# Decoder layer: chunked gated delta-rule attention, normalisation, context attention, rank-routed feed-forward

A Trainium2 kernel in raw Bass, and a series of changes to it. Each change is traced through the code, then its result is given.

The kernel runs in three stages, setup, attention and tail, each with one instruction stream per engine and explicit semaphores. Attention walks NS = 64 steps, HK heads times NC chunks, as a software pipeline: in iteration r the engines finish the state work of step r, solve the triangular system of step r + 1 and project step r + 2. The sync engine moves blocks between M8, M_units, Mt, N16, T16, Tc, Ut and U by DMA, each DMA adding 16 to a semaphore. The tensor engine writes eight fixed PSUM banks, the vector and scalar engines drain them, and gpsimd does small SBUF work such as low-part splits and powers. Order across engines comes from cumulative counts, most of which, such as `144 * s + 80`, grow by a fixed amount per step.

## The inputs

The reference program's inputs, by name, type and shape:

~~~text
x: float32 [4, 512, 512]
ctx_2048: float32 [4, 512, 512]
L0_attn_conv_w: float32 [8192, 1, 4]
L0_attn_w_qkv: float32 [512, 8192]
L0_attn_w_z: float32 [512, 4096]
L0_attn_w_b: float32 [512, 32]
L0_attn_w_a: float32 [512, 32]
L0_attn_w_out: float32 [4096, 512]
L0_attn_dt_bias: float32 [32]
L0_attn_A_log: float32 [32]
L0_attn_norm_w: float32 [128]
L0_xattn_w: float32 [512]
L0_xattn_u: float32 [512]
L0_ffn_A: float32 [64, 16, 512]
L0_ffn_B: float32 [64, 512, 16]
L0_ffn_W: float32 [512, 512]
L0_ffn_bias: float32 [512]
~~~

## The kernel

This version passes the check below. Parts that the changes do not touch are left out, as marked.

~~~python
from contextlib import ExitStack
import numpy as np
import concourse.bass as bass
from concourse import mybir
F32 = mybir.dt.float32
F32R = mybir.dt.float32r
ALU = mybir.AluOpType
ACT = mybir.ActivationFunctionType
AXX = mybir.AxisListType.X
B, S, D = 4, 512, 512
HV, HK, DH = 32, 16, 128
HJ = HV // HK
C = 128
NC = S // C
KT = D // 128
TAPS = 4
NT = B * NC
NA, NR, TOPK = 64, 16, 4
AR = NA * NR
Q = 32
NS = HK * NC
DIAG = 16 * 128 + 16
UNIT = 8 * DIAG
STEPS = 18
EPS_NORM, EPS_LN = 1e-6, 1e-5
PAIRS = (("hi", "hi"), ("hi", "lo"), ("lo", "hi"))
TERMS = [(k, a, b) for k in range(KT) for a, b in PAIRS]
SETUP_SEMS = """d_first d_in d_w d_scratch xs_hi xs_lo zeroed rows_in exs w_plus ln gates cums betas tokens w_hi w_lo""".split()
ATTENTION_SEMS = """d_x d_w d_conv d_decay d_ends d_wout d_acc d_ends_out d_M d_N d_T d_Tc
    w_hi w_lo proj halo xb y save tap silu z z_read
    E kq_turned K_read squares n2 r2 nk cf cfl gram M P v_turned Vn
    base Tc Uc X Xc Y T64 Y4_read XF xf UF U_done
    KS R QS O_state TR Dl De PD O_sum og SD S_first S_next ss f ron on on_turned onT_hi onT_lo wout_hi wout_lo out_proj acc ln_stats ln_rstd ln_x""".split()
TAIL_SEMS = """d_wkv d_raw0 d_raw1 d_tables d_ctx0 d_ctx1 d_ctx2 d_ctx3 d_out0 d_out1 fills
    nw ones tpos bias_hi bias_lo cols a diag w_hi w_lo stats1 rstd1 xn1
    kk E2 c r ev q p den rden rv num y
    by_token res stats2 rstd2 x2 turned2 x2hi x2lo
    arrows sq vec n2 m8 i8 idx pick mask chosen v zz
    zT_in zT base product stats3 rstd3 yn""".split()
def decoder_kernel(nc, a, out):
    with ExitStack() as ctx:
        t, names = {}, []
        def sb(scope, name, *shape, dtype=F32):
            full = f"{name}_{len(names)}"
            names.append(full)
            t[name] = scope.enter_context(nc.sbuf_tensor(full, list(shape), dtype))
            return t[name]
        def sems(scope, wanted):
            return {n: scope.enter_context(nc.semaphore(f"{n}_{len(names)}")) for n in wanted}
        dram = lambda name, shape: nc.dram_tensor(name, shape, F32, kind="Internal").ap()
# ... lines 51 to 53 left out
        banks = [ctx.enter_context(nc.psum_tensor(f"bank{i}", [128, 512], F32)) for i in range(8)]
# ... lines 55 to 113 left out
def setup(nc, a, t, banks, scratch, on):
# ... lines 115 to 119 left out
        def load(dst, src, sem):
            sp.dma_start(dst, src).then_inc(on[sem], 16)
        def save(c):
            for part in ("hi", "lo"):
                sp.wait_ge(on[f"xs_{part}"], c + 1)
                sp.dma_start(scratch[f"x_{part}"][c], split(part, c).rearrange("p k b t -> p (k b t)").bitcast(F32)).then_inc(on["d_scratch"], 16)
# ... lines 126 to 161 left out
    def tensor(pe):
        pe.wait_ge(on["d_first"], 16 * (4 + 2 * B))
        pe.wait_ge(on["zeroed"], 4)
        for bank, name in ((0, "wa"), (1, "wb")):
            for b in range(B):
                for k in range(KT):
                    mm = pe.matmul(banks[bank][:], lhsT=t[name][:, k, (3 - b) * HV:(7 - b) * HV], rhs=t["xT"][:, :, k, b, :],
                                   start=b + k == 0, stop=b + k == B + KT - 2)
            mm.then_inc(on["rows_in"], 1)
        for bank, name, sem in ((2, "cum", "cums"), (3, "beta", "betas")):
            pe.wait_ge(on[sem], 1)
            for c in range(NC):
                mm = pe.transpose(banks[bank][:, c * C:(c + 1) * C], t[name][:, c * C:(c + 1) * C], t["eye4"][:, 0, :])
            mm.then_inc(on["tokens"], 1)
    def scalar(act):
        act.wait_ge(on["d_first"], 16 * (4 + 2 * B))
        for c in range(NC):
            act.activation(split("hi", c), t["xT"][:, c], ACT.Copy).then_inc(on["xs_hi"], 1)
        act.activation(negA[:], negA[:], ACT.Exp).then_inc(on["exs"], 1)
        act.wait_ge(on["d_w"], 16 * KT)
        for j in range(6):
            act.activation(t["w_hi"][:, :, j], t["w_raw"][:, :, j], ACT.Copy).then_inc(on["w_hi"], 1)
        act.wait_ge(on["rows_in"], 1)
        act.activation(yrow[:], banks[0][:], ACT.Identity, bias=t["dt"][:]).then_inc(on["exs"], 1)
# ... lines 186 to 200 left out
    def vector(dve):
        def low(c):
            dve.wait_ge(on["xs_hi"], c + 1)
            dve.tensor_tensor(split("lo", c), t["xT"][:, c], split("hi", c), ALU.subtract).then_inc(on["xs_lo"], 1)
        for c in range(NC):
            low(c)
# ... lines 207 to 242 left out
def attention(nc, a, t, banks, scratch, on):
# ... lines 244 to 278 left out
    def sync(sp):
        def fetch_w(h):
            if h > 1:
                sp.wait_ge(on["w_lo"], 6 * (h - 1))
            sp.wait_ge(on["wout_lo"], HJ * h)
            for k in range(KT):
                sp.dma_start(t["w_raw"][:, k], a["w_proj"][h, :, k]).then_inc(on["d_w"], 16)
        def fetch_wout(h):
            if h:
                sp.wait_ge(on["w_lo"], 6 * h)
            for j in range(HJ):
                sp.dma_start(wout_raw[:, j], a["w_out"][h, :, j]).then_inc(on["d_wout"], 16)
        for r in range(-3, NS):
            s, p, n = r + 1, r + 2, r + 3
            if r == -3:
                for b in range(B):
                    sp.dma_start(scratch["ends"].rearrange("h (c b) -> h c b", b=B)[:, :, b], t["ends"][b * HV:(b + 1) * HV],
                                 allow_slow_non_contiguous=True).then_inc(on["d_ends_out"], 16)
            if 0 <= s < NS and s % NC == 0:
                fetch_wout(s // NC)
            if 0 <= p < NS and p % NC == 0:
                if p:
                    sp.wait_ge(on["tap"], 12 * p)
                sp.dma_start(t["convw"][:], a["conv_w"][p // NC]).then_inc(on["d_conv"], 16)
            if 0 <= s < NS:
                for half in range(2):
                    sp.wait_ge(on["M"], 2 * s + half + 1)
                    sp.dma_start(M_units[:, 4 * half:4 * half + 4], M8[:, 4 * half:4 * half + 4]).then_inc(on["d_M"], 16)
                sp.wait_ge(on["d_M"], 160 * s + 32)
                for h in range(2):
                    sp.dma_start(N16[32 * h:32 * h + 32, 0:256].rearrange("p (s t) -> p s t", t=16), M_diagonal(h)).then_inc(on["d_N"], 16)
                if s:
                    sp.wait_ge(on["XF"], s)
                for q in range(4):
                    own = slice(0, 64) if q < 2 else slice(64, 128)
                    sp.dma_start(Mt[rows(3 - q), :, own], M_units[rows(q), 4:8, own]).then_inc(on["d_M"], 16)
                for q in range(2):
                    for k in (2, 3):
                        sp.dma_start(Mt[rows(3 - q), :, rows(5 - k)], M_units[rows(q), 4:8, rows(k)]).then_inc(on["d_M"], 16)
            if 0 <= p < NS:
                if p:
                    sp.wait_ge(on["P"], 2 * p)
                sp.dma_start(t["E"][:].rearrange("p j b s -> p j (b s)"),
                             decay_rows[p % NC, p // NC].partition_broadcast(128)).then_inc(on["d_decay"], 16)
            if 0 <= s < NS:
                sp.wait_ge(on["base"], STEPS * (s + 1))
                for h in range(2):
                    sp.dma_start(T_diagonal(h), T16[32 * h:32 * h + 32, 0:256].rearrange("p (t s) -> p t s", s=16)).then_inc(on["d_T"], 16)
                sp.wait_ge(on["d_T"], 32 * (s + 1))
                if s:
                    sp.wait_ge(on["d_Tc"], 144 * s)
                sp.dma_start(Tc[:, 0:4], T_blocks[:, 0:4]).then_inc(on["d_Tc"], 16)
                for q in range(4):
                    sp.dma_start(Tc[rows(3 - q), 4:8], T_blocks[rows(q), 4:8]).then_inc(on["d_Tc"], 16)
            if 0 <= p < NS:
                if p >= 2:
                    sp.wait_ge(on["S_first"], 2 * ((p - 2) // NC + 1))
                    if scaled(p - 1):
                        sp.wait_ge(on["S_next"], 2 * scaled(p - 1))
                if p == 0:
                    sp.dma_start(t["acc"][:], a["x"].rearrange("b (c p) d -> p b c d", p=128)).then_inc(on["d_acc"], 16)
                    sp.wait_ge(on["d_ends_out"], 16 * B)
                sp.dma_start(two("ends", p)[:], ends_rows[p % NC, p // NC].partition_broadcast(128)).then_inc(on["d_ends"], 16)
            if 0 < n < NS:
                sp.wait_ge(on["z"], 2 * n)
                for part in ("hi", "lo"):
                    sp.dma_start(t[f"x_{part}"][:].rearrange("p k b t -> p (k b t)").bitcast(F32), scratch[f"x_{part}"][n % NC]).then_inc(on["d_x"], 16)
            if 0 <= r and n + 1 < NS and (n + 1) % NC == 0:
                fetch_w((n + 1) // NC)
            if 0 <= s < NS:
                sp.wait_ge(on["U_done"], s + 1)
                if s:
                    sp.wait_ge(on["TR"], 2 * s)
                for q in range(4):
                    sp.dma_start(t["U"][rows(q), 4:8], Ut[rows(3 - q)]).then_inc(on["d_Tc"], 16)
        sp.wait_ge(on["d_ends"], 16 * NS)
    def tensor(pe):
        def turn_kq(s):
            for k in range(2):
                if k == 0:
                    if s:
                        pe.wait_ge(on["xf"], s)
                    pe.wait_ge(on["silu"], 4 * s + 2)
                elif s:
                    pe.wait_ge(on["U_done"], s)
                for b in range(B):
                    mm = pe.transpose(solve_bank(k)[:, b * C:(b + 1) * C], two("kq", s)[:, b, k, :], eye)
                mm.then_inc(on["kq_turned"], 1)
        def gram(s):
            kq = two("kq", s)
            for half in range(2):
                b4 = solve_bank(half)[:].rearrange("p (b k s) -> p b k s", b=2, k=2)
                pe.wait_ge(on["squares"], 2 * s + half + 1)
                for i in range(2):
                    b = 2 * half + i
                    mm = pe.matmul(b4[:, i], lhsT=kq[:, b, 0, :], rhs=kq[:, b], start=True, stop=True)
                mm.then_inc(on["gram"], 1)
        def by_token(s):
            for j in range(HJ):
                pe.wait_ge(on["P"], 2 * s + j + 1)
                pe.wait_ge(on["silu"], 4 * s + 3 + j)
                for b in range(B):
                    mm = pe.transpose(solve_bank(j)[:, b * C:(b + 1) * C], t["conv"][:, HJ + j, b * C:(b + 1) * C], eye)
                mm.then_inc(on["v_turned"], 1)
        def x_part(s, n):
            x8 = blocks8(solve_bank(0))
            if n == 0:
                pe.wait_ge(on["d_M"], 160 * (s + 1))
                pe.wait_ge(on["d_Tc"], 144 * s + 80)
                pe.wait_ge(on["Vn"], 2 * s + 1)
                for u in range(8):
                    for q in range(4):
                        here = at(u, q)
                        mm = pe.matmul(x8[here, u], lhsT=M_at(u, here, rows(q)), rhs=Tc[here, u, :], start=True, stop=True)
            else:
                pe.wait_ge(on["Tc"], s + 1)
                for i in range(4):
                    for u in (i, i + 4):
                        for q in (0, 2):
                            here = at(u, q)
                            mm = pe.matmul(x8[at(u, q + 1), u], lhsT=M_at(u, here, rows(q + 1)), rhs=Tc[here, u, :], start=True, stop=True)
            mm.then_inc(on["X"], 1)
        def y_part(s, n):
            y8 = blocks8(solve_bank(1))
            pe.wait_ge(on["Xc"], 2 * s + n + 1)
            pe.wait_ge(on["Uc"], 2 * s + n + 1)
            if n == 0:
                pe.wait_ge(on["Vn"], 2 * s + 2)
                for u in range(8):
                    for q in range(4):
                        mm = pe.matmul(y8[rows(q), u], lhsT=Uc[rows(q), u, :], rhs=Xc[rows(q), u, :], start=True, stop=True)
            else:
                for i in range(4):
                    for u in (i, i + 4):
                        for q in (1, 3):
                            here = at(u, q)
                            mm = pe.matmul(y8[here, u], lhsT=Uc[here, u, :], rhs=Xc[here, u, :], start=True, stop=True)
            mm.then_inc(on["Y"], 1)
        def join_a(s):
            x64 = by_pair(solve_bank(0))
            pe.wait_ge(on["T64"], s + 1)
            for i in range(4):
                pe.matmul(x64[hi, i], lhsT=M8[lo, i, hi], rhs=T64[lo, i, :], start=True, stop=True)
                mm = pe.matmul(x64[lo, i], lhsT=Mt[hi, i, hi], rhs=T64[hi, i, :], start=True, stop=True)
            mm.then_inc(on["XF"], 1)
        def join_b(s):
            u64, U = by_pair(solve_bank(1)), t["U"]
            pe.wait_ge(on["xf"], s + 1)
            pe.wait_ge(on["Y4_read"], s + 1)
            for i in range(4):
                pe.matmul(u64[lo, i], lhsT=xf[hi, i, :], rhs=U[hi, i, hi], start=True, stop=True)
                mm = pe.matmul(u64[hi, i], lhsT=xf[lo, i, :], rhs=Ut[lo, i, hi], start=True, stop=True)
            mm.then_inc(on["UF"], 1)
        def read(s):
            if s % NC == 0:
                return
            kq = two("kq", s)
            for half in range(2):
# ... lines 437 to 446 left out
            for half in range(2):
                pe.wait_ge(on["acc"], 4 * (s - 1) + half + 3)
                for i in range(2):
                    b = 2 * half + i
                    mm = pe.matmul(banks[6 + half][:, i * 256:(i + 1) * 256], lhsT=kq[:, b, 1, :], rhs=St[:, b], start=True, stop=True)
                mm.then_inc(on["QS"], 1)
        def delta(s):
            rhs, U = R if s % NC else two("Vn", s), t["U"]
            for half in range(2):
                if s % NC:
                    pe.wait_ge(on["R"], 2 * later(s) + half + 1)
                else:
                    if s:
                        pe.wait_ge(on["acc"], 4 * (s - 1) + half + 1)
                    pe.wait_ge(on["Vn"], 2 * s + 2)
                pe.wait_ge(on["U_done"], s + 1)
                if half:
                    pe.wait_ge(on["d_Tc"], 144 * (s + 1))
                for i in range(4):
                    u = 4 * half + i
                    mm = pe.matmul(banks[4 + half][:, i * C:(i + 1) * C], lhsT=U[:, u, :], rhs=rhs[:, u // HJ, u % HJ], start=True, stop=True)
                mm.then_inc(on["TR"], 1)
        def output(s):
            P = two("P", s)
            for half in range(2):
                if s % NC:
                    pe.wait_ge(on["O_state"], 2 * later(s) + half + 1)
# ... lines 474 to 491 left out
        def turn(s, j):
            pe.wait_ge(on["og"], 2 * s + j + 1)
            pe.wait_ge(on["on"], 2 * s + j + 1)
            for b in range(B):
                mm = pe.transpose(banks[6 + j][:, b * C:(b + 1) * C], R[:, b, j], eye)
            mm.then_inc(on["on_turned"], 1)
        def out(s, b, j):
            if b < 2 and j == 0:
# ... lines 500 to 503 left out
                else:
                    pe.wait_ge(on["Dl"], 2 * s + b + 1)
            pe.wait_ge(on["onT_lo"], 2 * s + (2 if b >= 2 else j + 1))
            pe.wait_ge(on["wout_lo"], HJ * (s // NC) + j + 1)
            for i, (p, q) in enumerate(PAIRS):
# ... lines 509 to 512 left out
        def project(s, j):
            if j >= 2:
                pe.wait_ge(on["y"], 4 * s + j - 1)
            elif s:
                pe.wait_ge(on["z_read"], 2 * (s - 1) + j + 1)
            if j == 0 and s:
                pe.wait_ge(on["d_x"], 32 * s)
            if s >= NC:
                pe.wait_ge(on["w_lo"], 6 * (s // NC - 1) + j + 1)
            for i, (k, p, q) in enumerate(TERMS):
                mm = pe.matmul(banks[j % 2][:].rearrange("p (b t) -> p b t", b=B), lhsT=t[f"w_{p}"][:, k, j, :], rhs=t[f"x_{q}"][:, k],
                               start=i == 0, stop=i == len(TERMS) - 1)
            mm.then_inc(on["proj"], 1)
        def gate(s, b, terms=range(len(TERMS))):
            half, i = divmod(b, 2)
            if i == 0:
                pe.wait_ge(on["y"], 4 * s + 3 + half)
            if b == 0 and s >= NC:
                pe.wait_ge(on["w_lo"], 6 * (s // NC))
            for n in terms:
                k, p, q = TERMS[n]
                mm = pe.matmul(banks[half][:, i * 256:(i + 1) * 256], lhsT=t[f"x_{p}"][:, k, b, :], rhs=t[f"w_{q}"][:, k, 4:6, :],
                               start=n == 0, stop=n == len(TERMS) - 1)
            if i == 1 and n == len(TERMS) - 1:
                mm.then_inc(on["z"], 1)
        for r in range(-2, NS):
# ... lines 539 to 551 left out
            if solve:
                by_token(r + 1)
            if ahead:
                project(r + 2, 1)
            if state:
                output(r)
                update(r)
            if ahead:
                project(r + 2, 2)
                project(r + 2, 3)
                gate(r + 2, 0)
                gate(r + 2, 1)
                gate(r + 2, 2)
            if solve:
                x_part(r + 1, 0)
            if ahead:
                gate(r + 2, 3, range(0, 6))
            if state:
                turn(r, 0)
            if solve:
                y_part(r + 1, 0)
            if ahead:
                gate(r + 2, 3, range(6, 12))
            if state:
                turn(r, 1)
# ... lines 577 to 596 left out
    def scalar(act):
        def lengths_kq(s):
            K = two("K", s)
            for k in range(2):
                bank = solve_bank(k)
                act.wait_ge(on["kq_turned"], 2 * s + k + 1)
                if k == 0:
                    if grows(s):
                        if s >= 2 and grown(s - 1):
                            act.wait_ge(on["SD"], 2 * grown(s - 1))
                        act.activation(K[:].rearrange("p b d -> p (b d)"), bank[:], ACT.Copy).then_inc(on["K_read"], 1)
                    if s:
                        act.wait_ge(on["n2"], s)
# ... lines 610 to 614 left out
        def by_token(s):
            for j in range(HJ):
                act.wait_ge(on["v_turned"], 2 * s + j + 1)
                act.wait_ge(on["nk"], s + 1)
                if s >= 2:
                    act.wait_ge(on["TR"], 2 * (s - 2) + 2)
                for b in range(B):
                    op = act.activation(two("Vn", s)[:, b, j], solve_bank(j)[:, b * C:(b + 1) * C], ACT.Copy, scale=nk(s)[:, b:b + 1])
                op.then_inc(on["Vn"], 1)
        def place(s):
            act.wait_ge(on["Uc"], 2 * s + 2)
            if s:
                act.wait_ge(on["d_Tc"], 144 * s)
            for q in range(4):
                act.activation(Ut[rows(3 - q), :, rows(q)], Uc[rows(3 - q), 4:8], ACT.Copy)
        def join_a(s):
            act.wait_ge(on["XF"], s + 1)
            if s:
                act.wait_ge(on["UF"], s)
            act.activation(xf[:], by_pair(solve_bank(0)), ACT.Copy, scale=-1.0).then_inc(on["xf"], 1)
        def join_b(s):
            act.wait_ge(on["UF"], s + 1)
            act.activation(t["U"][lo, 0:4, hi], by_pair(solve_bank(1))[lo], ACT.Copy)
            act.activation(Ut[hi, :, hi], by_pair(solve_bank(1))[hi], ACT.Copy).then_inc(on["U_done"], 1)
        def read(s):
            if s % NC == 0:
# ... lines 641 to 649 left out
        def delta(s):
            for half in range(2):
                act.wait_ge(on["TR"], 2 * s + half + 1)
                act.wait_ge(on["cf"], s + 1)
                if s:
# ... lines 655 to 668 left out
        def update(s):
            if s % NC:
                return
            for half in range(2):
# ... lines 673 to 675 left out
                act.activation(St[:, 2 * half:2 * half + 2].rearrange("p b j d -> p (b j d)"), banks[4 + half][:],
                               ACT.Copy).then_inc(on["S_first"], 1)
        def lengths(s):
            act.wait_ge(on["SD"], 2 * grown(s + 1))
# ... lines 680 to 686 left out
        def normed(s):
            act.wait_ge(on["ron"], s + 1)
            act.wait_ge(on["TR"], 2 * s + 2)
            if s:
                act.wait_ge(on["on_turned"], 2 * s)
# ... lines 692 to 702 left out
        def split_wout(h, j):
            if h:
                act.wait_ge(on["out_proj"], 4 * NC * h)
            act.wait_ge(on["d_wout"], 16 * HJ * (h + 1))
            act.activation(t["wout_hi"][:, j], wout_raw[:, j], ACT.Copy).then_inc(on["wout_hi"], 1)
        def norm1(c):
            act.wait_ge(on["ln_rstd"], 2 * c + 2)
            for b in range(B):
                st, row = t["ln"][:, c, b], t["acc"][:, b, c]
                act.activation(row, row, ACT.Identity, bias=st[:, 11:12], scale=st[:, 9:10]).then_inc(on["ln_x"], 1)
        def project(s, j):
            bank = banks[j % 2]
            xb, y = t["xb"][:, j], t["conv"][:, j]
            act.wait_ge(on["proj"], 4 * s + j + 1)
            act.wait_ge(on["halo"], 4 * s + j + 1)
            act.activation(xb[:, :, TAPS - 1:], bank[:].rearrange("p (b t) -> p b t", b=B), ACT.Copy).then_inc(on["xb"], 1)
            act.wait_ge(on["d_conv"], 16 * (s // NC + 1))
            if s and j < 2:
                act.wait_ge(on["silu"], 4 * s + j - 3)
            elif s:
                act.wait_ge(on["v_turned"], 2 * (s - 1) + j - 1)
            act.activation(y, bank[:], ACT.Copy, scale=t["convw"][:, j, TAPS - 1:]).then_inc(on["y"], 1)
        def silu(s, j):
            kq, y3 = two("kq", s), t["conv"][:, j].rearrange("p (b t) -> p b t", b=B)
# ... lines 727 to 735 left out
            act.activation(dst, y3, ACT.Silu).then_inc(on["silu"], 1)
        def gate(s, half):
            act.wait_ge(on["z"], 2 * s + half + 1)
            if s >= 2:
                act.wait_ge(on["og"], 2 * (s - 2) + 2)
            act.activation(two("sz", s)[:, 2 * half:2 * half + 2].rearrange("p b j d -> p (b j d)"), banks[half][:],
                           ACT.Silu).then_inc(on["z_read"], 1)
        def split(s, j):
            if s and s % NC == 0:
                if j < 4:
                    act.wait_ge(on["proj"], 4 * (s - 1) + j + 1)
                else:
                    act.wait_ge(on["z"], 2 * s)
                act.wait_ge(on["d_w"], 16 * KT * (s // NC))
                act.activation(t["w_hi"][:, :, j], t["w_raw"][:, :, j], ACT.Copy).then_inc(on["w_hi"], 1)
        for r in range(-3, NS):
            state, solve, ahead, fresh = r >= 0, 0 <= r + 1 < NS, 0 <= r + 2 < NS, r + 3 < NS
# ... lines 753 to 809 left out
    def vector(dve):
        def decays(s):
            dve.wait_ge(on["d_decay"], 16 * (s + 1))
            for j in range(HJ):
                dve.tensor_tensor_scan(t["E"][:, j].rearrange("p b s -> p (b s)"), t["E"][:, j].rearrange("p b s -> p (b s)"),
                                       t["eye4"][:].rearrange("p b s -> p (b s)"), 0.0, ALU.mult, ALU.add).then_inc(on["E"], 1)
# ... lines 816 to 827 left out
        def gram(s):
# ... lines 829 to 841 left out
            for half in range(2):
                b4 = solve_bank(half)[:].rearrange("p (b k s) -> p b k s", b=2, k=2)
                dve.wait_ge(on["gram"], 2 * s + half + 1)
                if half == 0:
                    dve.wait_ge(on["cf"], s + 1)
                    if s:
                        dve.wait_ge(on["XF"], s)
                for i in range(2):
                    b = 2 * half + i
# ... lines 851 to 861 left out
        def base(s):
            done = lambda n: dve.wait_ge(on["base"], STEPS * s + n)
            N2, T2, N4, T4 = diagonal(N16, 2), diagonal(T16, 2), diagonal(N16, 4), diagonal(T16, 4)
            pairs = lambda n: prods[:, 8 * n:8 * n + 8].rearrange("p (b i) -> p b i", i=2)
            dve.wait_ge(on["d_N"], 32 * (s + 1))
            dve.tensor_scalar(T2[:, :, 1, 0], N2[:, :, 0, 1], -1.0, None, ALU.mult).then_inc(on["base"], 1)
            dve.tensor_scalar(T4[:, :, 2:4, 1], N4[:, :, 1, 2:4], -1.0, None, ALU.mult).then_inc(on["base"], 1)
            done(1)
            dve.scalar_tensor_tensor(out=pairs(0), in0=N4[:, :, 1, 2:4], scalar=-1.0, in1=T4[:, :, 1, 0].unsqueeze(2).broadcast_to([64, 4, 2]),
                                     op0=ALU.mult, op1=ALU.mult).then_inc(on["base"], 1)
            done(3)
            dve.scalar_tensor_tensor(out=T4[:, :, 2:4, 0], in0=N4[:, :, 0, 2:4], scalar=-1.0, in1=pairs(0),
                                     op0=ALU.mult, op1=ALU.add).then_inc(on["base"], 1)
            done(4)
            dve.tensor_tensor(pairs(1), T4[:, :, 2, 0:2], T4[:, :, 3, 2].unsqueeze(2).broadcast_to([64, 4, 2]), ALU.mult).then_inc(on["base"], 1)
            done(5)
            dve.tensor_tensor(T4[:, :, 3, 0:2], T4[:, :, 3, 0:2], pairs(1), ALU.add).then_inc(on["base"], 1)
            for m, first in ((4, 6), (8, 14)):
                count = 8 // m
# ... lines 881 to 884 left out
                W = lambda b: W16[:, b * m * m:(b + 1) * m * m].rearrange("p (i j) -> p i j", i=m)
                for b in range(count):
                    done(first)
                    dve.tensor_tensor(terms(b), wide(N2m[:, b, up, down].rearrange("p k i -> p i k"), 2),
                                      wide(T2m[:, b, up, up].rearrange("p k j -> p j k"), 1), ALU.mult).then_inc(on["base"], 1)
                for b in range(count):
                    done(first + b + 1)
                    dve.tensor_reduce(W(b), terms(b), AXX, ALU.add, negate=True).then_inc(on["base"], 1)
                for b in range(count):
                    done(first + count + b + 1)
                    dve.tensor_tensor(terms(b), wide(T2m[:, b, down, down], 2), wide(W(b).rearrange("p k j -> p j k"), 1),
                                      ALU.mult).then_inc(on["base"], 1)
                for b in range(count):
                    done(first + 2 * count + b + 1)
                    dve.tensor_reduce(T2m[:, b, down, up], terms(b), AXX, ALU.add).then_inc(on["base"], 1)
        def turn_T(s, n):
            if n == 0:
                dve.wait_ge(on["d_Tc"], 144 * s + 80)
                if s:
                    dve.wait_ge(on["xf"], s)
            else:
                dve.wait_ge(on["Tc"], s + 1)
            dve.transpose(Uc[:], Tc[:]).then_inc(on["Uc"], 1)
        def x_part(s, n):
            x8 = blocks8(solve_bank(0))
            dve.wait_ge(on["X"], 2 * s + n + 1)
            if n == 0:
                op = dve.tensor_tensor(Xc[:], x8, below, ALU.mult)
            else:
                op = dve.tensor_scalar(Xc[:], x8, -1.0, None, ALU.mult)
            op.then_inc(on["Xc"], 1)
        def y_part(s, n):
            y8, U = blocks8(solve_bank(1)), t["U"]
            if n == 0:
                dve.wait_ge(on["Y"], 2 * s + 1)
                dve.wait_ge(on["Uc"], 2 * s + 1)
                dve.tensor_tensor(Tc[:], Tc[:], y8, ALU.add).then_inc(on["Tc"], 1)
                return
            dve.wait_ge(on["Tc"], s + 1)
            if s:
                dve.wait_ge(on["XF"], s)
            for q in range(4):
                dve.tensor_copy(T64[rows(q), :, q % 2 * Q:q % 2 * Q + Q], Tc[rows(q), q // 2 * 4:q // 2 * 4 + 4])
            dve.wait_ge(on["Y"], 2 * s + 2)
            dve.tensor_copy(T64[rows(1), :, 0:Q], y8[rows(1), 0:4])
            dve.tensor_copy(T64[rows(2), :, Q:2 * Q], y8[rows(2), 4:8]).then_inc(on["T64"], 1)
            dve.wait_ge(on["Uc"], 2 * s + 2)
            if s:
                dve.wait_ge(on["TR"], 2 * s)
                dve.wait_ge(on["d_Tc"], 144 * s)
            for q in range(4):
                dve.tensor_copy(U[rows(q), 0:4, rows(q)], Uc[rows(q), 0:4])
            for q in (0, 2):
                dve.transpose(U[rows(q), 0:4, rows(q + 1)], y8[rows(q + 1), 0:4])
                op = dve.transpose(Ut[rows(3 - q), :, rows(q + 1)], y8[rows(2 - q), 4:8])
            op.then_inc(on["Y4_read"], 1)
        def output(s):
            for half in range(2):
                o2 = O[:, 2 * half:2 * half + 2].rearrange("p b j d -> p (b j d)")
# ... lines 944 to 957 left out
        def update(s):
            if s % NC == 0 or not grows(s):
                return
            for half in range(2):
                dve.wait_ge(on["SD"], 2 * grown(s) + half + 1)
                dve.wait_ge(on["QS"], 2 * (later(s) + 1))
                dve.wait_ge(on["d_ends"], 16 * (s + 1))
                for i in range(4):
                    b, j = divmod(4 * half + i, HJ)
# ... lines 967 to 969 left out
        def factors(s):
            f, r2q = t["f"], r2(s)[:, 4:8].unsqueeze(2).broadcast_to([128, B, HJ])
            dve.wait_ge(on["ss"], 2 * s + 2)
            dve.wait_ge(on["r2"], s + 1)
            if s:
                dve.wait_ge(on["ron"], s)
            dve.tensor_tensor(by2(f[:]), by2(t["ss"][:]), r2q, ALU.mult).then_inc(on["f"], 1)
            dve.wait_ge(on["f"], 4 * s + 1)
            dve.tensor_scalar(f[:], f[:], 1.0 / DH, EPS_NORM * DH, ALU.mult, ALU.add).then_inc(on["f"], 1)
            dve.wait_ge(on["f"], 4 * s + 2)
            dve.reciprocal(f[:], f[:]).then_inc(on["f"], 1)
            dve.wait_ge(on["f"], 4 * s + 3)
            dve.tensor_tensor(by2(f[:]), by2(f[:]), r2q, ALU.mult).then_inc(on["f"], 1)
        def out(s, b):
            if s + b == 0:
                dve.wait_ge(on["d_acc"], 16)
            dve.wait_ge(on["out_proj"], 4 * s + b + 1)
            dve.tensor_tensor(t["acc"][:, b, s % NC, :], banks[4 + b][:], t["acc"][:, b, s % NC, :], ALU.add).then_inc(on["acc"], 1)
        def taps(s, j, which=range(TAPS - 1)):
            xb, y3 = t["xb"][:, j], t["conv"][:, j].rearrange("p (b t) -> p b t", b=B)
            for i in which:
                n = 12 * s + 3 * j + i
                if i == 0:
                    dve.wait_ge(on["y"], 4 * s + j + 1)
                else:
                    dve.wait_ge(on["tap"], n)
                dve.scalar_tensor_tensor(out=y3, in0=xb[:, :, i:i + C], scalar=t["convw"][:, j, i:i + 1], in1=y3,
                                         op0=ALU.mult, op1=ALU.add).then_inc(on["tap"], 1)
# ... lines 998 to 1014 left out
        for r in range(-2, NS):
# ... lines 1016 to 1024 left out
            if solve:
                base(r + 1)
            if r == NS - 2:
                norm1(1)
            if state:
                output(r)
                update(r)
            early = TAPS - 1 if r % NC in (0, NC - 1) else 1
            if ahead:
                taps(r + 2, 1, range(early))
            if r == NS - 1:
                norm1(2)
            if state:
                factors(r)
            if ahead:
                taps(r + 2, 1, range(early, TAPS - 1))
                taps(r + 2, 2)
            if solve:
                turn_T(r + 1, 0)
                x_part(r + 1, 0)
            if ahead:
                taps(r + 2, 3, (0,))
            if solve:
                y_part(r + 1, 0)
            if state:
                turn(r, 0)
            if solve:
                turn_T(r + 1, 1)
                x_part(r + 1, 1)
            if state:
                turn(r, 1)
# ... lines 1056 to 1069 left out
        def gram(s):
            pool.wait_ge(on["n2"], s + 1)
            if s >= 2:
                pool.wait_ge(on["Vn"], 2 * (s - 2) + 2)
            pool.tensor_tensor(nk(s), n2(s)[:, 0:4], t["half"][:, 0:4], ALU.pow).then_inc(on["nk"], 1)
        def split_wout(h, j):
            if h:
                pool.wait_ge(on["out_proj"], 4 * NC * h)
            pool.wait_ge(on["wout_hi"], HJ * h + j + 1)
            pool.tensor_tensor(t["wout_lo"][:, j], wout_raw[:, j], t["wout_hi"][:, j], ALU.subtract).then_inc(on["wout_lo"], 1)
        def factors(s):
            pool.wait_ge(on["f"], 4 * s + 4)
            if s:
                pool.wait_ge(on["on"], 2 * s)
            pool.tensor_tensor(t["ron"][:], t["f"][:], t["half"][:], ALU.pow).then_inc(on["ron"], 1)
# ... lines 1085 to 1093 left out
        def after(s, j):
            xb, halo, n = t["xb"][:, j], t["halo"][:, j], 4 * s + j
            pool.wait_ge(on["xb"], n + 1)
            pool.wait_ge(on["halo"], n + 1)
            pool.tensor_copy(halo, xb[:, :, C:C + TAPS - 1]).then_inc(on["save"], 1)
        def split(s, j):
            if s and s % NC == 0:
                pool.wait_ge(on["w_hi"], 6 * (s // NC - 1) + j + 1)
                pool.tensor_tensor(t["w_lo"][:, :, j], t["w_raw"][:, :, j], t["w_hi"][:, :, j], ALU.subtract).then_inc(on["w_lo"], 1)
# ... lines 1103 to 1146 left out
def tail(nc, a, t, banks, out, on):
# ... lines 1148 to 1161 left out
        def fetch(i):
            if i >= KT:
                sp.wait_ge(on["ev"], i - KT + 1)
                sp.wait_ge(on["rv"], i - KT + 1)
            sp.dma_start(t["ctx"][:, i % KT, :], ctxT[:, i % KT, i // KT, :]).then_inc(on[f"d_ctx{i % KT}"], 16)
        def store(i):
            sp.wait_ge(on["yn"], i + 1)
            sp.dma_start(by_out[:, i // NC, i % NC, :], two("yo", i)[:]).then_inc(on[f"d_out{i % 2}"], 16)
        def fetch_weights(k):
            if k >= 2:
                sp.wait_ge(on["w_lo"], 2 * (k - 1))
            for name in "AW":
                sp.dma_start(t[f"{name}_raw"][:, k % 2], a[f"ffn_{name}"][part(k)]).then_inc(on[f"d_raw{k % 2}"], 16)
# ... lines 1175 to 1194 left out
    def tensor(pe):
# ... lines 1196 to 1220 left out
        def arrows(i):
            pe.wait_ge(on["x2lo"], i + 1)
            pe.wait_ge(on["w_lo"], 2 * KT)
            for h in range(2):
# ... lines 1225 to 1229 left out
                mm.then_inc(on["arrows"], 1)
        def base(i):
            pe.wait_ge(on["bias_lo"], 3)
            if i >= 2:
# ... lines 1234 to 1236 left out
            mm = pe.matmul(joined(i)[:], lhsT=t["ones_r"][:], rhs=t["bias_2"][:], start=False, stop=False)
            mm.then_inc(on["base"], 1)
        def turn_z(i, h):
            pe.wait_ge(on["zz"], i + 1)
# ... lines 1241 to 1269 left out
    def scalar(act):
        def norm1(b):
            st, row = two("st", b), t["acc"][:, b, NC - 1]
            act.wait_ge(on["rstd1"], 2 * b + 2)
            act.activation(row, row, ACT.Identity, bias=st[:, 11:12], scale=st[:, 9:10]).then_inc(on["xn1"], 1)
        def split(k):
            act.wait_ge(on["diag"], k + 1)
            act.activation(by_rank(t["A_hi"][:, k]), by_arrow(t["A_raw"][:, k % 2]).rearrange("p a r -> p r a"),
                           ACT.Copy).then_inc(on["w_hi"], 1)
            act.activation(t["W_hi"][:, k], t["W_raw"][:, k % 2], ACT.Copy).then_inc(on["w_hi"], 1)
        def weights(i):
            act.wait_ge(on["c"], i + 1)
# ... lines 1282 to 1285 left out
        def norm2(i):
            sn = two("sn", i)
            act.wait_ge(on["rstd2"], 2 * i + 2)
            act.activation(tokens(i), tokens(i), ACT.Identity, bias=sn[:, 11:12], scale=sn[:, 9:10]).then_inc(on["x2"], 1)
        def turn_x(i):
            act.wait_ge(on["turned2"], i + 1)
            if i >= 2:
                act.wait_ge(on["base"], i - 1)
            act.activation(two("x2hi", i)[:].rearrange("p k s -> p (k s)"), banks[2][:], ACT.Copy).then_inc(on["x2hi"], 1)
        def squares(i, h):
            s = slice(h * 512, (h + 1) * 512)
# ... lines 1297 to 1301 left out
            if i >= 2:
                act.wait_ge(on["v"], i - 1)
            act.activation(two("vec", i)[:, s], banks[3 + h][:], ACT.Copy).then_inc(on["vec"], 1)
        def turn_z(i, h):
            act.wait_ge(on["zT_in"], 2 * i + h + 1)
# ... lines 1307 to 1316 left out
        act.wait_ge(on["d_wkv"], 64)
        act.activation(t["bias_hi"][:], t["bias_row"][:], ACT.Copy).then_inc(on["bias_hi"], 1)
        norm1(0)
        act.wait_ge(on["cols"], 4)
# ... lines 1321 to 1343 left out
    def vector(dve):
# ... lines 1345 to 1351 left out
        def norm1(b):
            if b >= 2:
                dve.wait_ge(on["xn1"], b - 1)
            stats(t["acc"][:, b, NC - 1], two("st", b), "stats1", b)
# ... lines 1356 to 1372 left out
        def bias():
            lo = t["bias_row"]
            dve.wait_ge(on["bias_hi"], 1)
            dve.tensor_tensor(lo[:], lo[:], t["bias_hi"][:].bitcast(F32), ALU.subtract).then_inc(on["bias_lo"], 1)
            dve.wait_ge(on["bias_lo"], 1)
            dve.tensor_scalar(lo[:], lo[:], eye[0:2, 1:2], None, ALU.mult).then_inc(on["bias_lo"], 1)
            dve.wait_ge(on["bias_lo"], 2)
            dve.scalar_tensor_tensor(out=t["bias_2"][:], in0=t["bias_hi"][:].bitcast(F32), scalar=eye[0:2, 0:1], in1=lo[:], op0=ALU.mult,
# ... lines 1381 to 1408 left out
        def reciprocal(i):
            e = two("e", i)
            dve.wait_ge(on["den"], i + 1)
            dve.reciprocal(e[:], e[:]).then_inc(on["rden"], 1)
# ... lines 1413 to 1425 left out
        def turn_x(i):
            hi = two("x2hi", i)[:].rearrange("p k s -> p (k s)")
            dve.wait_ge(on["x2hi"], i + 1)
            if i >= 2:
                dve.wait_ge(on["base"], i - 1)
            dve.tensor_tensor(two("x2lo", i)[:].rearrange("p k s -> p (k s)"), banks[2][:], hi.bitcast(F32),
                              ALU.subtract).then_inc(on["x2lo"], 1)
# ... lines 1433 to 1465 left out
        def norm3(i):
            dve.wait_ge(on["product"], i + 1)
            if i >= 2:
                dve.wait_ge(on["yn"], i - 1)
            stats(joined(i)[:], two("sm", i), "stats3", i)
# ... lines 1471 to 1497 left out
        def factor(st, stats, rstd, i):
            pool.wait_ge(on[stats], 4 * i + 4)
            pool.tensor_tensor(st[:, 9:10], st[:, 8:9], mhalf, ALU.pow).then_inc(on[rstd], 1)
            pool.wait_ge(on[rstd], 2 * i + 1)
            pool.tensor_tensor(st[:, 11:12], st[:, 9:10], st[:, 10:11], ALU.mult).then_inc(on[rstd], 1)
        def diagonal(k):
            pool.wait_ge(on[f"d_raw{k % 2}"], 32 * (k // 2 + 1))
            block = t["W_raw"][:, k % 2, part(k)]
            pool.tensor_tensor(block, block, eye, ALU.add).then_inc(on["diag"], 1)
        def split(k):
            pool.wait_ge(on["w_hi"], 2 * k + 1)
            pool.tensor_tensor(by_rank(t["A_lo"][:, k]), by_arrow(t["A_raw"][:, k % 2]).rearrange("p a r -> p r a"),
                               by_rank(t["A_hi"][:, k]).bitcast(F32), ALU.subtract).then_inc(on["w_lo"], 1)
            pool.wait_ge(on["w_hi"], 2 * k + 2)
            pool.tensor_tensor(t["W_lo"][:, k], t["W_raw"][:, k % 2], t["W_hi"][:, k].bitcast(F32), ALU.subtract).then_inc(on["w_lo"], 1)
# ... lines 1513 to 1518 left out
        def numerator(i):
            num = two("num", i)
            pool.wait_ge(on["rv"], i + 1)
            pool.wait_ge(on["p"], i + 1)
            pool.tensor_tensor(num[:], num[:], two("p", i)[:, prev], ALU.add).then_inc(on["num"], 1)
# ... lines 1524 to 1554 left out
def kernel(x, ctx_2048, L0_attn_conv_w, L0_attn_w_qkv, L0_attn_w_z, L0_attn_w_b, L0_attn_w_a, L0_attn_w_out,
# ... lines 1556 to 1559 left out
    def arr(v):
        return np.ascontiguousarray(v)
# ... lines 1562 to 1572 left out
    arrays = {
# ... lines 1574 to 1578 left out
        "eye4": np.tile(np.eye(128, dtype=np.float32)[:, None, :], (1, 4, 1)), "level": level,
# ... lines 1580 to 1582 left out
        "iota": np.tile(np.arange(NA, dtype=np.float32)[None, :], (128, 1)),
# ... lines 1584 to 1586 left out
    for name, v in arrays.items():
        arrays[name] = v = arr(v)
        args[name] = nc.dram_tensor(f"in_{name}", v.shape, F32, kind="ExternalInput").ap()
    out = nc.dram_tensor("out_y", (B, S, D), F32, kind="ExternalOutput").ap()
# ... lines 1591 to 1594 left out
~~~

## The check

Each version is built for the chip and then run in the instruction-level simulator with its race detector on. The run must end, and the outputs must be finite and agree with the reference within bounds. A version can fail by a data race (a PSUM bank conflict among them), a semaphore race, a deadlock, NaN or inf, wrong values, a read of memory that it has not written, or a refusal by the build. The simulator fills memory that was never written with NaN and refuses most reads of bytes that still belong to an earlier tile.

## Change 1, to the kernel above

~~~diff
--- before.py
+++ after.py
@@ -345,12 +345,6 @@
                     sp.dma_start(t[f"x_{part}"][:].rearrange("p k b t -> p (k b t)").bitcast(F32), scratch[f"x_{part}"][n % NC]).then_inc(on["d_x"], 16)
             if 0 <= r and n + 1 < NS and (n + 1) % NC == 0:
                 fetch_w((n + 1) // NC)
-            if 0 <= s < NS:
-                sp.wait_ge(on["U_done"], s + 1)
-                if s:
-                    sp.wait_ge(on["TR"], 2 * s)
-                for q in range(4):
-                    sp.dma_start(t["U"][rows(q), 4:8], Ut[rows(3 - q)]).then_inc(on["d_Tc"], 16)
         sp.wait_ge(on["d_ends"], 16 * NS)
     def tensor(pe):
         def turn_kq(s):
@@ -383,20 +377,17 @@
         def x_part(s, n):
             x8 = blocks8(solve_bank(0))
             if n == 0:
-                pe.wait_ge(on["d_M"], 160 * (s + 1))
-                pe.wait_ge(on["d_Tc"], 144 * s + 80)
+                pe.wait_ge(on["d_Tc"], 16 * (s + 1))
                 pe.wait_ge(on["Vn"], 2 * s + 1)
-                for u in range(8):
-                    for q in range(4):
-                        here = at(u, q)
-                        mm = pe.matmul(x8[here, u], lhsT=M_at(u, here, rows(q)), rhs=Tc[here, u, :], start=True, stop=True)
             else:
                 pe.wait_ge(on["Tc"], s + 1)
-                for i in range(4):
-                    for u in (i, i + 4):
-                        for q in (0, 2):
-                            here = at(u, q)
-                            mm = pe.matmul(x8[at(u, q + 1), u], lhsT=M_at(u, here, rows(q + 1)), rhs=Tc[here, u, :], start=True, stop=True)
+            for u in range(8):
+                if n == 0:
+                    for q in range(4):
+                        mm = pe.matmul(x8[rows(q), u], lhsT=M8[rows(q), u, rows(q)], rhs=Tc[rows(q), u, :], start=True, stop=True)
+                else:
+                    for q in (0, 2):
+                        mm = pe.matmul(x8[rows(q + 1), u], lhsT=M8[rows(q), u, rows(q + 1)], rhs=Tc[rows(q), u, :], start=True, stop=True)
             mm.then_inc(on["X"], 1)
         def y_part(s, n):
             y8 = blocks8(solve_bank(1))
~~~

The change removes the DMAs from Ut into U and makes x_part read M8 in plain row order for all units, with d_Tc at 16 * (s + 1) as its one wait on a DMA count. Two things are to be checked: whether the remaining increments of d_Tc reach the 144-per-step counts that sync, place, y_part and delta await, and whether Tc units 4:8 have landed in the row order x_part reads.

Each step keeps five loads into Tc, `Tc[:, 0:4]` and four of `Tc[rows(3 - q), 4:8]`, at 16 each, so d_Tc grows by 80. The four removed loads from Ut into U supplied the other 64. The 144 that sync awaits at s = 1, and that delta(0) awaits, is therefore out of reach. Both waits come late: base(1) follows the vector engine's wait on X, and delta(0) needs U_done, so x_part(0, 0) runs first.

There, block q of units 4:8 lies on rows(3 - q), while x_part pairs `M8[rows(q), u, rows(q)]` with `Tc[rows(q), u, :]`, so those units meet the wrong block.

Nor have they surely landed. The tensor engine awaits 16 at s = 0, while five loads with no wait between them raise d_Tc towards 80. The Trainium skill's DMA page says that each participating SDMA engine posts its own +1, and that loads in flight on one semaphore fill each other's count. Sixteen increments may be pieces of several loads, so the wait names no particular load: a semaphore race.

Verdict: it fails with a semaphore race.

Result: the version failed with a semaphore race.

~~~text
SemaphoreRace: PE (I-25908) waits for semaphore $128 d_Tc_73 >= 16, which can be met by SP (I-298) (incremented it to 16) and also by SP (I-302) (incremented it to 80): on hardware the wait may pass after either.
~~~

## Change 2, to the kernel above

~~~diff
--- before.py
+++ after.py
@@ -304,17 +304,9 @@
                 for half in range(2):
                     sp.wait_ge(on["M"], 2 * s + half + 1)
                     sp.dma_start(M_units[:, 4 * half:4 * half + 4], M8[:, 4 * half:4 * half + 4]).then_inc(on["d_M"], 16)
-                sp.wait_ge(on["d_M"], 160 * s + 32)
+                sp.wait_ge(on["d_M"], 32 * (s + 1))
                 for h in range(2):
                     sp.dma_start(N16[32 * h:32 * h + 32, 0:256].rearrange("p (s t) -> p s t", t=16), M_diagonal(h)).then_inc(on["d_N"], 16)
-                if s:
-                    sp.wait_ge(on["XF"], s)
-                for q in range(4):
-                    own = slice(0, 64) if q < 2 else slice(64, 128)
-                    sp.dma_start(Mt[rows(3 - q), :, own], M_units[rows(q), 4:8, own]).then_inc(on["d_M"], 16)
-                for q in range(2):
-                    for k in (2, 3):
-                        sp.dma_start(Mt[rows(3 - q), :, rows(5 - k)], M_units[rows(q), 4:8, rows(k)]).then_inc(on["d_M"], 16)
             if 0 <= p < NS:
                 if p:
                     sp.wait_ge(on["P"], 2 * p)
@@ -325,11 +317,7 @@
                 for h in range(2):
                     sp.dma_start(T_diagonal(h), T16[32 * h:32 * h + 32, 0:256].rearrange("p (t s) -> p t s", s=16)).then_inc(on["d_T"], 16)
                 sp.wait_ge(on["d_T"], 32 * (s + 1))
-                if s:
-                    sp.wait_ge(on["d_Tc"], 144 * s)
-                sp.dma_start(Tc[:, 0:4], T_blocks[:, 0:4]).then_inc(on["d_Tc"], 16)
-                for q in range(4):
-                    sp.dma_start(Tc[rows(3 - q), 4:8], T_blocks[rows(q), 4:8]).then_inc(on["d_Tc"], 16)
+                sp.dma_start(Tc[:], T_blocks).then_inc(on["d_Tc"], 16)
             if 0 <= p < NS:
                 if p >= 2:
                     sp.wait_ge(on["S_first"], 2 * ((p - 2) // NC + 1))
~~~

The change removes the DMAs that fill Mt, loads Tc with one DMA in place of five, and adjusts sync's waits on d_M and d_Tc. Two things are to be checked: whether d_M and d_Tc still reach the 160 * (s + 1) and 144 * s + 80 that x_part awaits, and whether Mt and Tc units 4:8 hold what x_part and join_a read through M_at, at and Mt.

In step 0 sync issues two M_units loads at 16 each, so d_M reaches 32; the eight removed Mt loads supplied the other 128. `sp.dma_start(Tc[:], T_blocks)` brings d_Tc to 16. The tensor engine's x_part(0, 0) awaits d_M at 160 and d_Tc at 80, and the vector engine's turn_T(0, 0) awaits d_Tc at 80. Neither count is there.

The contents are wrong too: join_a still reads `Mt[hi, i, hi]`, whose loads are gone, and units 4:8 of Tc stay on rows(q) where the removed loads used rows(3 - q). The waits stop the kernel before these values are used.

The circle closes through z. At r = -1 sync has n = 2 and stands at `sp.wait_ge(on["z"], 2 * n)`, awaiting 4, ahead of the U loads and of step 1's M_units loads. Step 0's gates gave 2 and gate(1, 1) the third. The fourth belongs to gate(1, 3), queued behind x_part(0, 0). The tensor engine waits for sync's loads, and sync waits for the tensor engine's z.

Verdict: it deadlocks.

Result: the version deadlocked.

~~~text
DeadlockException: Deadlock detected!
simulate(): machine quiescent with 19 timeline(s) still parked — deadlock:
  core 0 I-14083: parked on SemWait { wait: SyncWait { sync_type: semaphore, id: 128, ant_name: Some("d_Tc_73"), wait_mode: sem_ge_imm, wait_value: Some(80), wait_reg: None }, receive_overhead_ns: 7 }
  core 0 I-14085: parked on DeviceAcquire { device: Engine { engine: DVE, component: WAIT_STAGE }, role: OTHER, parts: DeviceParts { mask: 65535, mode: 0 } }
  core 0 I-14087: parked on DeviceAcquire { device: Engine { engine: DVE, component: WAIT_STAGE }, role: OTHER, parts: DeviceParts { mask: 65535, mode: 0 } }
  core 0 I-14089: parked on DeviceAcquire { device: Engine { engine: DVE, component: WAIT_STAGE }, role: OTHER, parts: DeviceParts { mask: 65535, mode: 0 } }
[cut]
~~~

## Change 3, to the kernel above

~~~diff
--- before.py
+++ after.py
@@ -304,17 +304,13 @@
                 for half in range(2):
                     sp.wait_ge(on["M"], 2 * s + half + 1)
                     sp.dma_start(M_units[:, 4 * half:4 * half + 4], M8[:, 4 * half:4 * half + 4]).then_inc(on["d_M"], 16)
-                sp.wait_ge(on["d_M"], 160 * s + 32)
+                sp.wait_ge(on["d_M"], 96 * s + 32)
                 for h in range(2):
                     sp.dma_start(N16[32 * h:32 * h + 32, 0:256].rearrange("p (s t) -> p s t", t=16), M_diagonal(h)).then_inc(on["d_N"], 16)
                 if s:
                     sp.wait_ge(on["XF"], s)
                 for q in range(4):
-                    own = slice(0, 64) if q < 2 else slice(64, 128)
-                    sp.dma_start(Mt[rows(3 - q), :, own], M_units[rows(q), 4:8, own]).then_inc(on["d_M"], 16)
-                for q in range(2):
-                    for k in (2, 3):
-                        sp.dma_start(Mt[rows(3 - q), :, rows(5 - k)], M_units[rows(q), 4:8, rows(k)]).then_inc(on["d_M"], 16)
+                    sp.dma_start(Mt[rows(3 - q)], M_units[rows(q), 4:8]).then_inc(on["d_M"], 16)
             if 0 <= p < NS:
                 if p:
                     sp.wait_ge(on["P"], 2 * p)
@@ -383,7 +379,7 @@
         def x_part(s, n):
             x8 = blocks8(solve_bank(0))
             if n == 0:
-                pe.wait_ge(on["d_M"], 160 * (s + 1))
+                pe.wait_ge(on["d_M"], 96 * (s + 1))
                 pe.wait_ge(on["d_Tc"], 144 * s + 80)
                 pe.wait_ge(on["Vn"], 2 * s + 1)
                 for u in range(8):
@@ -419,7 +415,8 @@
             pe.wait_ge(on["T64"], s + 1)
             for i in range(4):
                 pe.matmul(x64[hi, i], lhsT=M8[lo, i, hi], rhs=T64[lo, i, :], start=True, stop=True)
-                mm = pe.matmul(x64[lo, i], lhsT=Mt[hi, i, hi], rhs=T64[hi, i, :], start=True, stop=True)
+                for q in (2, 3):
+                    mm = pe.matmul(x64[at(i + 4, q), i], lhsT=Mt[hi, i, rows(q)], rhs=T64[hi, i, :], start=True, stop=True)
             mm.then_inc(on["XF"], 1)
         def join_b(s):
             u64, U = by_pair(solve_bank(1)), t["U"]
~~~

The change fills Mt with four full-width DMAs in place of eight partial ones, rescales the d_M counts, and splits join_a's second matmul by column block. Two things are to be checked: whether join_a's matmuls pair each Mt column block with the x64 rows that xf and join_b expect, and whether 96 * s + 32 and 96 * (s + 1) match the d_M increments issued by then.

`Mt[hi, i, rows(q)]` now holds column block q of M_units unswapped. x_part reads block q of unit u at `Tc[here, u, :]` with `here = at(u, q)`, and the loads put block q of units 4:8 on rows(3 - q). So at(i + 4, 2) is rows(1) and at(i + 4, 3) is rows(0). The removed `rows(5 - k)` loads swapped blocks 2 and 3, and one matmul then wrote block 3 to rows(0) and block 2 to rows(1) of `x64[lo, i]`. The same rows result, as xf and join_b need. x_part itself uses column blocks q and, for even q, q + 1, which lie in the unswapped `own` half.

Per step, two M_units loads and four Mt loads at 16 make 96. Before the N16 loads, `96 * s + 32` is everything issued. At x_part, `96 * (s + 1)` is again the whole total, since sync passes to step s + 1 only after U_done at s + 1, which lies behind this x_part. Mt is rewritten after XF, set by join_a's last matmul; the TensorE page states that matmuls complete in program order.

Verdict: it passes the check.

Result: the version passed the check.
